# A change to a kernel

A Trainium2 kernel in raw Bass. Each change is traced through the code before it is run; then its result is given, and at the end why.

## The inputs

From the reference program:

~~~python
kernel_name = 'mk_gnn_preln_d4_gnn_r8_c6f7a5'
~~~

The reference program's inputs, by name, type and shape:

~~~text
x: float32 [6250, 96]
src: int32 [200000]
dst: int32 [200000]
edge_attr_32: float32 [200000, 32]
L0_gnn_W_in: float32 [96, 96]
L0_gnn_b_in: float32 [96]
L0_gnn_gcn_W: float32 [3, 96, 96]
L0_gnn_gcn_b: float32 [3, 96]
L0_gnn_W_out: float32 [96, 96]
L0_gnn_b_out: float32 [96]
L1_gnn_W1: float32 [96, 96]
L1_gnn_b1: float32 [96]
L1_gnn_a1: float32 [1]
L1_gnn_W2: float32 [96, 96]
L1_gnn_b2: float32 [96]
L2_gnn_mW1: float32 [128, 96]
L2_gnn_mb1: float32 [96]
L2_gnn_mW2: float32 [96, 96]
L2_gnn_mb2: float32 [96]
L2_gnn_gW1: float32 [128, 96]
L2_gnn_gb1: float32 [96]
L2_gnn_gW2: float32 [96, 1]
L2_gnn_gb2: float32 [1]
L2_gnn_uW1: float32 [192, 96]
L2_gnn_ub1: float32 [96]
L2_gnn_uW2: float32 [96, 96]
L2_gnn_ub2: float32 [96]
L2_gnn_ln_g: float32 [96]
L2_gnn_ln_b: float32 [96]
L3_gnn_qW: float32 [96, 96]
L3_gnn_kW: float32 [96, 96]
L3_gnn_vW: float32 [96, 96]
~~~

## The kernel

This version passes the check below. Parts that the changes do not touch are left out, as marked.

~~~python
from contextlib import ExitStack
import numpy as np
import concourse.bass as bass
from concourse import mybir
F32 = mybir.dt.float32
BF16 = mybir.dt.bfloat16
I32 = mybir.dt.int32
ALU = mybir.AluOpType
ACT = mybir.ActivationFunctionType
AX_X = mybir.AxisListType.X
N = 6250
EDGES = 200000
D = 96
# ... lines 14 to 16 left out
P = 128
TILES = -(-N // P)
NPAD = TILES * P
FULL = N // P
REST = N - FULL * P
GRP = 4
GROUPS = -(-TILES // GRP)
CH = P
U = 14
ITER = -(-EDGES // (CH * 2 * U))
STEPS = ITER * 2 * U
E = CH * STEPS
# ... lines 29 to 36 left out
MW = D + 1
# ... lines 38 to 45 left out
WIN = 3 * P
SETS = 7
GRPS = TILES * P // GD
QG = GRPS // SETS
PER = P // GD
ROW = 392
# ... lines 52 to 57 left out
GW = 3 * D
BIASES = ["L0_gnn_b_in", "L0_gnn_b_out", "L1_gnn_b1", "L1_gnn_b2", "L2_gnn_mb1", "L2_gnn_gb1", "L2_gnn_mb2",
          "L2_gnn_ub1", "L2_gnn_ub2", "L2_gnn_ln_g", "L2_gnn_ln_b"]
WEIGHTS = ["W_in_T", "gcn_T0", "gcn_T1", "gcn_T2", "W_out_T", "L1_gnn_W1", "L1_gnn_W2", "mW1_x", "gW1_x",
           "L2_gnn_mW2", "uW1_x", "uW1_a", "L2_gnn_uW2", "L3_gnn_qW", "L3_gnn_kW", "L3_gnn_vW"]
C_ID, C_TRI, C_IOTA = 0, P, 2 * P
C_BEFORE = C_IOTA + GRP * P
C_TRASH = C_BEFORE + P
C_GRP = C_TRASH + 1
C_BOUND = C_GRP + GROUPS
# ... lines 68 to 74 stand in the diff
SLOTS = 4
MT = 7
# ... lines 77 to 90 left out
def build(nc, x, src, dst, row_heads, src_rows, dst_rows, edge_t, consts, weights, bias, gcn_b, scalars, gate_w, mg_edge, qk_w, out):
    def dram(name, shape, dt=F32):
        return nc.dram_tensor(name, shape, dt, kind="Internal").ap()
    table = dram("table", (NPAD, D))
# ... lines 95 to 105 left out
    def by_tile(ap):
        return ap.rearrange("(t p) f -> p t f", p=P)
    with ExitStack() as ctx:
# ... lines 109 to 112 left out
        def sem(name):
            return ctx.enter_context(nc.semaphore(name))
        X = sb("X", [P, TILES, D])
        H = sb("H", [P, TILES, D])
        T = sb("T", [P, TILES, D])
        VA = sb("VA", [P, TILES * (D + AW)])
        V = VA[:, 0:TILES * D].rearrange("p (t f) -> p t f", t=TILES)
        AGG = VA[:, TILES * D:].rearrange("p (t f) -> p t f", t=TILES)
        KV = VA[:, 0:TILES * 2 * D].rearrange("p (t f) -> p t f", t=TILES)
        GA = sb("GA", [P, 2 * ROOM * (GW + 2 * D)])
        G = GA[:, 0:2 * U * GW].rearrange("p (h u f) -> p h u f", h=2, u=U)
# ... lines 124 to 133 left out
        flags = sb("flags", [CH, 4])
        flag = sb("flag", [P, 1], I32)
        small = sb("small", [CH, 4, U * HEADS])
        C = sb("C", [P, C_W])
        W = sb("W", [D, len(WEIGHTS), D])
        B = sb("B", [P, len(BIASES) + 3, D])
# ... lines 140 to 142 left out
        hT = sb("hT", [D, 2, GRP * P])
        deg = sb("deg", [P, TILES])
        dinv = sb("dinv", [P, TILES])
        has_in = sb("has_in", [P, TILES])
        ends = sb("ends", [P, TILES], I32)
        st = sb("st", [P, 5, TILES])
# ... lines 149 to 155 left out
        g_flat = G[:, :, :, :].rearrange("p h u f -> p (h u f)")
        a_flat = GA[:, 2 * U * GW:]
        lo_bits = [a_flat[0:CH, h * U * P // 2:(h + 1) * U * P // 2].bitcast(BF16).rearrange("p (u f) -> p u f", u=U)
                   for h in (0, 1)]
        hi_bits = [g_flat[0:CH, h * 1024:h * 1024 + U * 64 // 2].bitcast(BF16).rearrange("p (u f) -> p u f", u=U)
                   for h in (0, 1)]
# ... lines 162 to 168 stand in the diff
        t_flat = T[:, :, :].rearrange("p t f -> p (t f)")
# ... lines 170 to 175 left out
        found = sets(va, E // ROW, ROW).bitcast(I32)
        win_at = E // ROW + SETS * ROW
        win_d = sets(va, win_at, WIN).bitcast(I32)
# ... lines 179 to 201 left out
        row_f = s_flat[0:QG, SETS:2 * SETS]
        base_f = s_flat[0:QG, 2 * SETS:3 * SETS]
        row_i = s_flat[0:QG, 3 * SETS:4 * SETS].bitcast(I32)
        base_i = s_flat[0:QG, 4 * SETS:5 * SETS].bitcast(I32)
# ... lines 206 to 232 left out
        after = SLOTS * HEADS * SB
# ... lines 234 to 237 left out
        p_tr = [ps(f"p_tr{k}", [P, 512]) for k in (0, 1)]
        p_mm = [ps(f"p_mm{k}", [P, 512]) for k in (0, 1)]
        p_c = [*p_tr, *p_mm]
        p_four = ps("p_e", [P, 4, 512])
        p_e = [p_four[:, k, :] for k in range(4)]
# ... lines 243 to 250 left out
        inputs_landed = sem("inputs_landed")
# ... lines 252 to 254 left out
        flags_summed = sem("flags_summed")
# ... lines 256 to 265 stand in the diff
        nodes_landed = sem("nodes_landed")
# ... lines 267 to 277 left out
        bd_cleared = sem("bd_cleared")
# ... lines 279 to 283 left out
        onehot_ready = sem("onehot_ready")
# ... lines 285 to 292 stand in the diff
        product = sem("product")
        product_used = sem("product_used")
# ... lines 295 to 346 left out
        def wait(eng, s, v):
            if not isinstance(v, int) or v > 0:
                eng.wait_ge(s, v)
        def first(i):
# ... lines 351 to 365 left out
        def both_ways(eng, way):
            eng.wait_ge(flag_ready, 1)
# ... lines 368 to 380 left out
        def across(b):
            return min(SB, NPAD - b * SB)
        def tiles_of(b):
            return range(GRP * b, min(GRP * b + GRP, TILES))
        def width(n):
            return D if n < CONVS else MW if n == GATE else AW
        def wait_scattered(eng, n, i, h):
            if not first(i):
                for a in range(ACCS):
                    eng.wait_ge(scattered[n][a], i * (32 * acc_steps(a)) + 16 * acc_steps(a) * (h - 1))
# ... lines 391 to 397 stand in the diff
        def _(sp):
            def load(to, of):
                sp.dma_start(to, of).then_inc(inputs_landed, 16)
            sp.dma_start(heads_i, row_heads.unsqueeze(0).to_broadcast((QG, E // ROW))).then_inc(consts_landed, 16)
            sp.dma_start(C[:, :], consts).then_inc(consts_landed, 16)
            sp.dma_start(real_d, dst_c).then_inc(keys_landed, 16)
# ... lines 404 to 419 stand in the diff
                                 g_flat[:, 0:AROWS // P * AW]).then_inc(zeros_landed, 16)
            def put_tables(k, *tables):
                for g in range(GROUPS):
                    sp.wait_ge(table_ready, (k - 1) * GROUPS + g + 1)
                    group = slice(GRP * g, min(GRP * g + GRP, TILES))
                    for to, of in tables:
                        sp.dma_start(by_tile(to)[:, group, :], of[:, group, :]).then_inc(table_stored, 16)
# ... lines 427 to 451 left out
            def place_nodes():
                by_set = "(s q k) -> q s k"
                sp.wait_ge(nodes_counted, 1)
                sp.dma_start(node_deg.rearrange(by_set, s=SETS, k=GD), deg_n).then_inc(nodes_stored, 16)
                sp.dma_start(node_ends.rearrange(by_set, s=SETS, k=GD), ends_n).then_inc(nodes_stored, 16)
# ... lines 457 to 528 left out
            def put_out(k):
                sp.wait_ge(out_ready, k + 1)
                full = slice(GRP * k, min(GRP * k + GRP, FULL))
                if full.stop > full.start:
                    sp.dma_start(by_tile(out[0:FULL * P, :])[:, full, :], X[:, full, :]).then_inc(out_stored, 16)
            def attention():
# ... lines 535 to 540 left out
                sp.dma_start(out[FULL * P:N, :], X[0:REST, FULL, :]).then_inc(out_stored, 16)
                sp.wait_ge(out_stored, 16 * GROUPS)
            def way(fast):
# ... lines 544 to 568 left out
                for k, piece in enumerate(pieces):
                    sp.wait_ge(out_ready, k + 1)
                    full = slice(piece.start, min(piece.stop, FULL))
                    sp.dma_start(by_tile(out[0:FULL * P, :])[:, full, :], X[:, full, :]).then_inc(out_stored, 16)
                sp.dma_start(out[FULL * P:N, :], X[0:REST, FULL, :]).then_inc(out_stored, 16)
                sp.wait_ge(out_stored, 16 * (PIECES + 1))
            both_ways(sp, way)
        @block.gpsimd
        def _(pool):
# ... lines 578 to 589 stand in the diff
                pool.wait_ge(sources_landed, 16)
                pool.wait_ge(table_stored, 16 * GROUPS * 2)
                for k in range(2 * ITER):
                    wait(pool, hidden_ready, BANKS * (k - 1))
# ... lines 594 to 635 left out
            def attention():
                pool.wait_ge(gelu_wanted, 1)
                pool.memset(Vt, 0.0).then_inc(values_cleared, 1)
                pool.tensor_copy(ident_b, C[:, C_ID:C_ID + P]).then_inc(values_cleared, 1)
# ... lines 640 to 647 left out
            def way(fast):
                if fast:
# ... lines 650 to 655 stand in the diff
                    scatter_pass(GATE, CONVS + 2)
                    scatter_pass(ATTEND, CONVS + 4)
            both_ways(pool, way)
        @block.tensor
        def _(pe):
# ... lines 661 to 670 stand in the diff
                    pe.wait_ge(onehot_ready, i * 2 + (1 + h))
                    for j in range(U):
# ... lines 673 to 679 left out
                    count(i, 1)
# ... lines 681 to 686 stand in the diff
            def turn_lists():
                pe.wait_ge(lists_ready, 1)
                for k in range(2 * SETS):
                    wait(pe, lists_kept, k - 3)
# ... lines 691 to 694 left out
                pe.wait_ge(lists_kept, 2 * SETS)
            def count_pairs():
# ... lines 697 to 703 left out
                def count(d, b):
                    for g in range(PER):
# ... lines 706 to 711 left out
                        wait(pe, counts_moved, d * PER + (g + 1 - DEPTH))
                        for c in range(3):
                            r = (g * 3 + c) % (3 * DEPTH)
                            mm = pe.matmul(p_e[g % DEPTH][:, 0:KEYS], hot_lo[r], hot_key[r], start=c == 0, stop=c == 2)
                        mm.then_inc(counts_ready, 1)
# ... lines 717 to 727 stand in the diff
                    for t in range(GRP * g, min(GRP * g + GRP, TILES)):
                        o = (t - GRP * g) * P
                        mm = pe.transpose(p_tr[k % 2][0:D, o:o + P], h_in[:, t, 0:D], ident)
                    mm.then_inc(turned, 1)
                turn(0)
                for g in range(GROUPS):
                    if g + 1 < GROUPS:
                        turn(g + 1)
                    k = at["turn"] + g
                    pe.wait_ge(hT_ready, k + 1)
                    for tiles_in in bank_tiles(g, len(ws)):
                        wait(pe, product_used, at["mm"] - 1)
                        for j, t in enumerate(tiles_in):
                            o = t - GRP * g
                            mm = pe.matmul(p_mm[at["mm"] % 2][:, j * cols:(j + 1) * cols],
                                           hT[:, k % 2, o * P:(o + 1) * P], w_all, start=True, stop=True)
                        mm.then_inc(product, 1)
                        at["mm"] += 1
                at["turn"] += GROUPS
            def close():
                for g in range(GROUPS):
                    pe.wait_ge(open_ready, g + 1)
                    wait(pe, product_used, at["mm"] - 1)
# ... lines 751 to 754 left out
                    mm.then_inc(product, 1)
# ... lines 756 to 774 left out
            def edge_products(i, h):
                pe.wait_ge(edge_landed[h], i * 16 + 16)
                for g in range(UG):
                    wait(pe, edge_added, i * (2 * UG) + (h * UG + g - 1))
# ... lines 779 to 818 left out
            def dense_heads(h_in):
# ... lines 820 to 823 left out
                def turn(g):
                    k = at["turn"] + g
                    wait(pe, hT_ready, k - 1)
                    for t in tiles_of(g):
                        o = (t - GRP * g) * P
                        mm = pe.transpose(p_tr[k % 2][0:D, o:o + P], h_in[:, t, 0:D], ident)
                    mm.then_inc(turned, 1)
# ... lines 831 to 850 left out
            def attention():
                def mask(n):
# ... lines 853 to 856 left out
                    wait(pe, weighed, 2 * (n - 1))
# ... lines 858 to 862 left out
                def scores(n):
                    b, d = n // TILES, n % TILES
                    for e in (3, 0, 1, 2):
                        rows = slice(e * HW, (e + 1) * HW)
                        if e == 3:
                            wait(pe, exps_ready, 3 * (n - 1))
                            if b and d == LAG + 1:
                                pe.wait_ge(heads_used, b)
                        elif e != 1:
                            wait(pe, exps_ready, 3 * (n - 1) + 1 + e // 2)
                        to = p_e[e] if e < 3 else p_last[n % 2]
# ... lines 874 to 877 left out
                def values(n):
                    b, d = n // TILES, n % TILES
                    if d == 0:
                        wait(pe, heads_ready, b)
# ... lines 882 to 897 left out
                pe.wait_ge(product_used, at["mm"])
                pe.wait_ge(values_cleared, 3)
                steps = GROUPS * TILES
                for n in range(steps + LAG):
# ... lines 902 to 907 left out
                    if n < steps:
# ... lines 909 to 915 stand in the diff
                    elif n:
# ... lines 917 to 919 left out
                if fast:
# ... lines 921 to 929 stand in the diff
                convolution(3)
                dense(H, ["L1_gnn_W2"])
# ... lines 932 to 944 left out
                else:
                    dense(H, ["L3_gnn_qW", "L3_gnn_kW", "L3_gnn_vW"])
                    scatter_pass(ATTEND)
# ... lines 948 to 955 stand in the diff
                    act.wait_ge(lists_turned, k + 1)
                    act.activation(to.rearrange("p (q c) -> p c q", c=3),
                                   p_e[k % 4][:, 0:3 * QG].rearrange("p (c q) -> p c q", c=3), ACT.Copy
                                   ).then_inc(lists_kept, 1)
            def move_counts():
                def move(d, b):
                    to = blk[b].rearrange("p (s n) -> p s n", n=P)
# ... lines 963 to 967 left out
                    for g in range(PER):
                        act.wait_ge(counts_ready, d * PER + (g + 1))
                        act.activation(to[:, :, g * GD:(g + 1) * GD],
# ... lines 971 to 980 stand in the diff
                    group = slice(GRP * g, min(GRP * g + GRP, TILES))
                    act.activation(parts[:, group, 0, :], T[:, group, :], ACT.Copy).then_inc(cast_ready, 1)
                for g in range(GROUPS):
                    k = at["turn"]
                    act.wait_ge(turned, k + 1)
                    if g >= 2:
                        act.wait_ge(product, at["mm"] + products(g - 1, n_w))
                    cols = min(GRP, TILES - GRP * g) * P
                    act.activation(hT[:, k % 2, 0:cols], p_tr[k % 2][0:D, 0:cols], ACT.Copy).then_inc(hT_ready, 1)
                    at["turn"] += 1
                    if cast and g >= 2:
                        first_part(g - 2)
                if cast:
                    first_part(GROUPS - 2)
                    first_part(GROUPS - 1)
                at["mm"] += products(GROUPS, n_w)
            def gate(i, h, to):
                act.wait_ge(logit_ready, i * 2 + (1 + h))
                act.activation(to, small[:, 0, 0:U], ACT.Sigmoid, bias=sc[0:CH, 1:2]).then_inc(gate_ready, 1)
            def sum_pass():
                def body(i):
                    for h in (0, 1):
                        wait(act, sums_ready[h], i)
# ... lines 1004 to 1031 left out
            def dense_heads():
                for g in range(GROUPS):
                    k = at["turn"]
                    act.wait_ge(turned, k + 1)
                    if g >= 2:
                        act.wait_ge(product, at["mm"] + g - 1)
                    act.activation(hT[:, k % 2, 0:across(g)], p_tr[k % 2][0:D, 0:across(g)], ACT.Copy
                                   ).then_inc(hT_ready, 1)
# ... lines 1040 to 1044 left out
            def attention():
                for b in range(GROUPS):
                    for n in range(TILES * b, TILES * (b + 1)):
                        e = slot[n % SLOTS][:, :, 0:across(b)]
                        act.wait_ge(scores_ready, 2 * n + 1)
                        wait(act, summed, n - SLOTS + 1)
                        act.activation(e[:, 0:2, :], p_pair[:, :, 0:across(b)], ACT.Exp).then_inc(exps_ready, 1)
                        act.wait_ge(scores_ready, 2 * n + 2)
                        act.activation(e[:, 2, :], p_e[2][:, 0:across(b)], ACT.Exp).then_inc(exps_ready, 1)
                        act.activation(e[:, 3, :], p_last[n % 2][:, 0:across(b)], ACT.Exp).then_inc(exps_ready, 1)
# ... lines 1055 to 1057 left out
            def move_heads(b):
                act.wait_ge(summed, TILES * (b + 1))
                if b >= 2:
                    act.wait_ge(heads_turned, b - 1)
# ... lines 1062 to 1068 stand in the diff
                    elif n == 0:
                        move_counts()
# ... lines 1071 to 1078 stand in the diff
                dense()
                root()
                dense(cast=fast)
# ... lines 1082 to 1095 left out
                act.activation(T[:, :, :], T[:, :, :], ACT.Gelu).then_inc(gelu_nodes, 1)
# ... lines 1097 to 1107 left out
        def _(dve):
# ... lines 1109 to 1113 left out
            def bias_index(name):
                return BIASES.index(name) if name in BIASES else len(BIASES) + int(name)
            def per_feature(name):
# ... lines 1117 to 1124 stand in the diff
            dve.drain()
            dve.tensor_reduce(rank, below, AX_X, ALU.add)
# ... lines 1127 to 1133 stand in the diff
                              key_d[:, LAGS + 1:wide], ALU.is_equal)
            dve.drain()
            dve.tensor_reduce(flags[:, 0:1], t_flat[0:CH, 0:wide - 1], AX_X, ALU.max)
# ... lines 1137 to 1143 stand in the diff
            dve.tensor_reduce(rank, below_row, AX_X, ALU.add)
            dve.drain()
            dve.scalar_tensor_tensor(out=base_f, in0=row_f, scalar=float(ROW), in1=rank, op0=ALU.mult, op1=ALU.add)
# ... lines 1147 to 1153 stand in the diff
                              ALU.is_equal)
            dve.tensor_copy(lastg[:, 0:1], real_d[:, STEPS - 1:STEPS])
            dve.drain()
            dve.tensor_scalar(lastg[:, 1:GROUPS], C[0:CH, C_GRP + 1:C_GRP + GROUPS], lastg[:, 0:1], -1.0,
                              ALU.subtract, ALU.mult)
# ... lines 1159 to 1165 stand in the diff
            dve.tensor_scalar(place, place, float(GD), 1.0, ALU.min, ALU.add)
            dve.drain()
# ... lines 1168 to 1176 left out
            dve.tensor_scalar(ends_n, place_ends, -1.0, 0.0, ALU.add, ALU.max).then_inc(nodes_counted, 1)
            dve.tensor_reduce(flags[0:QG, 3:4], deg_n.rearrange("p s k -> p (s k)"), AX_X, ALU.add)
# ... lines 1179 to 1185 stand in the diff
                dve.tensor_single_scalar(lo_i, win_s, P - 1, ALU.bitwise_and)
                dve.tensor_single_scalar(hi_i, win_s, 7, ALU.arith_shift_right)
# ... lines 1188 to 1193 left out
            def mark_pairs(bias_name, finish):
# ... lines 1195 to 1197 left out
                def mark(d, b):
# ... lines 1199 to 1203 left out
                    for g in range(PER):
                        if g % 2 == 0:
                            wait(dve, counts_ready, d * PER + (g + 2 - DEPTH))
# ... lines 1207 to 1218 left out
                dve.wait_ge(lists_kept, 2 * SETS)
# ... lines 1220 to 1239 stand in the diff
                dve.drain()
                rsqrt(1.0)
                dve.tensor_copy(dinv[:, :], st[:, 2, :])
            def degrees():
                dve.wait_ge(zeros_landed, 16 * ACCS)
                dve.wait_ge(sources_found, 16 * SETS)
                dve.tensor_single_scalar(dst_hi.bitcast(I32), real_d, 7, ALU.arith_shift_right)
                dve.tensor_single_scalar(dst_lo.bitcast(I32), real_d, P - 1, ALU.bitwise_and)
# ... lines 1248 to 1265 left out
                dve.tensor_copy(deg[:, :], p_e[0][:, 0:TILES]).then_inc(deg_ready, 1)
                dve.drain()
                invert_degrees()
                dve.wait_ge(cum_ready, 1)
                dve.tensor_copy(st[:, 4, :], p_mm[1][:, 0:TILES])
                dve.memset(st[:, 0, :], 1.0)
                dve.drain()
                dve.tensor_tensor_scan(st[:, 3, :], st[:, 0, :], st[:, 4, :], 0.0, ALU.mult, ALU.add)
                dve.drain()
                dve.tensor_tensor(st[:, 3, :], st[:, 3, :], st[:, 4, :], ALU.subtract)
                dve.drain()
                dve.tensor_tensor(st[:, 3, :], st[:, 3, :], p_mm[0][:, 0:TILES], ALU.add)
                dve.drain()
                dve.tensor_scalar(ends[:, :], st[:, 3, :], -1.0, 0.0, ALU.add, ALU.max)
                dve.drain()
            def moments(to, of, tmp, one):
                def pair(ap):
                    return ap.unsqueeze(2).to_broadcast([P, ap.shape[1], D])
# ... lines 1284 to 1295 left out
            def norm(to, of, tmp, relu=False, centred=False):
                if not centred:
                    moments(to, of, tmp, slice(0, TILES))
                rsqrt(1e-5)
                if relu:
                    dve.scalar_tensor_tensor(out=to[:, :, :], in0=to[:, :, :], scalar=0.0, in1=per_node(st[:, 2, :]),
                                             op0=ALU.max, op1=ALU.mult).then_inc(nodes_ready, 1)
                else:
                    dve.tensor_tensor(to[:, :, :], to[:, :, :], per_node(st[:, 2, :]), ALU.mult)
                dve.drain()
# ... lines 1306 to 1314 left out
            def dense(tos, ready=False, biases=None, factor=None, base=None, table=False,
                      split=None):
                if ready:
                    dve.sem_inc(nodes_ready, 1)
                for g in range(GROUPS):
                    for tiles_in in bank_tiles(g, len(tos)):
                        dve.wait_ge(product, at["mm"] + 1)
                        n_t = len(tiles_in)
                        group = slice(tiles_in.start, tiles_in.stop)
                        held = p_mm[at["mm"] % 2][:, 0:n_t * len(tos) * D].rearrange(
                            "p (t k f) -> p t k f", t=n_t, k=len(tos))
                        for k, to in enumerate(tos):
                            rows = held[:, :, k, :]
                            to = to[:, group, 0:D]
                            if biases:
                                bias_row = B[:, bias_index(biases[k]), :].unsqueeze(1).to_broadcast([P, n_t, D])
                                op = dve.tensor_tensor(to, rows, bias_row, ALU.add)
                            elif factor is not None:
                                op = dve.tensor_tensor(to, rows, factor[:, group].unsqueeze(2).to_broadcast(
                                    [P, n_t, D]), ALU.mult)
                            elif base is not None:
                                op = dve.tensor_tensor(to, rows, base[:, group, :], ALU.add)
                            else:
                                op = dve.tensor_copy(to, rows)
                        op.then_inc(product_used, 1)
                        at["mm"] += 1
                    if table:
                        dve.drain()
                        dve.sem_inc(table_ready, 1)
                    if split is not None and g:
                        split_group(g - 1, split)
                if split is not None:
                    split_group(GROUPS - 1, split)
                dve.drain()
# ... lines 1349 to 1392 left out
            def sum_pass():
# ... lines 1394 to 1417 left out
                for g in range(GROUPS):
                    if g + 1 < GROUPS:
                        open_nodes(g + 1)
                    n_t = min(GRP, TILES - GRP * g)
                    to = AGG[:, GRP * g:GRP * g + n_t, 0:MW]
# ... lines 1423 to 1427 left out
                    dve.tensor_tensor(to, to, p_mm[at["mm"] % 2][:, 0:n_t * MW].rearrange("p (t f) -> p t f", t=n_t),
                                      ALU.add).then_inc(product_used, 1)
# ... lines 1430 to 1476 left out
            def scatter_pass(n):
# ... lines 1478 to 1503 left out
                if n < ATTEND:
                    dve.memset(g_flat, 0.0).then_inc(zeros_wanted, 1)
            def dense_heads():
                dve.wait_ge(values_cleared, 3)
                for g in range(GROUPS):
                    n_t = len(tiles_of(g))
# ... lines 1510 to 1512 left out
                    dve.wait_ge(product, at["mm"] + 1)
                    dve.tensor_copy(Vt[:, GRP * g:GRP * g + n_t, :, 0:DH],
                                    p_mm[at["mm"] % 2][:, 0:n_t * D].rearrange("p (t e f) -> p t e f", t=n_t, e=HEADS)
                                    ).then_inc(product_used, 1)
                    at["mm"] += 1
            def finish_heads(b):
                n_t = len(tiles_of(b))
# ... lines 1520 to 1531 left out
                dve.tensor_tensor(of, of, done_t[:, 0:n_t, :], ALU.add).then_inc(out_ready, 1)
            def attention():
                for b in range(GROUPS):
                    for n in range(TILES * b, TILES * (b + 1)):
                        dve.wait_ge(mask_ready, n + 1)
                        for pair in (0, 1):
                            e = slot[n % SLOTS][:, 2 * pair:2 * pair + 2, 0:across(b)]
                            dve.wait_ge(clipped, 2 * n + pair + 1)
                            dve.tensor_tensor(e, e, p_mm[n % 2][:, 0:across(b)].unsqueeze(1).to_broadcast(
                                [P, 2, across(b)]), ALU.mult).then_inc(weighed, 1)
                        if b and n % TILES == LAG - 1:
# ... lines 1543 to 1549 stand in the diff
                        if n:
                            adjacency(n, bias_name, finish)
# ... lines 1552 to 1561 left out
                    finish(slice(0, TILES), T)
                def add_to_x(of):
                    dve.tensor_tensor(X[:, :, :], X[:, :, :], of, ALU.add)
# ... lines 1565 to 1578 stand in the diff
                def relu_step(of, tmp):
                    dve.scalar_tensor_tensor(out=H[:, of, :], in0=AGG[:, of, 0:D], scalar=0.0, in1=H[:, of, :],
                                             op0=ALU.max, op1=ALU.add)
                for n in range(3):
                    convolution(n, str(n), relu_step)
                    dve.drain()
                    dve.sem_inc(nodes_ready, 1)
# ... lines 1586 to 1594 left out
                dve.sem_inc(nodes_ready, 1)
# ... lines 1596 to 1615 left out
                dve.sem_inc(nodes_ready, 1)
# ... lines 1617 to 1640 left out
def kernel(**inputs):
# ... lines 1642 to 1651 left out
    src, dst = (np.concatenate([a[k], pads]) for k in ("src", "dst"))
# ... lines 1653 to 1678 left out
~~~

## The check

Each version is built for the chip and then run in the instruction-level simulator with its race detector on. The run must end, and the outputs must be finite and agree with the reference within bounds. A version can fail by a data race, a semaphore race, a deadlock, NaN or inf, wrong values, a read of memory that it has not written, or a refusal by the build. The simulator fills memory that was never written with NaN and refuses most reads of bytes that still belong to an earlier tile.

## Change 1, to the kernel above

~~~diff
--- before.py
+++ after.py
@@ -68,7 +68,7 @@
 C_W = C_BOUND + SETS
 CONVS = 5
 GATE, ATTEND = CONVS, CONVS + 1
-FAST_STAGES = 13
+FAST_STAGES = 12
 HW = 32
 SB = GRP * P
 LAG = 3
@@ -162,7 +162,8 @@
         h_flat = H[:, :, :].rearrange("p t f -> p (t f)")
         v_flat = V[:, :, :].rearrange("p t f -> p (t f)")
         wide = STEPS + 2 * LAGS
-        key_d = h_flat[0:CH, 0:wide].bitcast(I32)
+        key_d = a_flat[0:CH, SETS * WIN:SETS * WIN + wide].bitcast(I32)
+        normed = g_flat[:, 0:TILES * D].rearrange("p (t f) -> p t f", t=TILES)
         real_d = key_d[:, LAGS:LAGS + STEPS]
         r_flat = R[:, :, :, :].rearrange("p h u f -> p (h u f)")
         va = VA[:, :]
@@ -256,10 +257,9 @@
         flag_ready = sem("flag_ready")
         cleared = sem("cleared")
         consts_landed = sem("consts_landed")
-        rows_wanted = sem("rows_wanted")
-        rows_found = sem("rows_found")
-        windows_wanted = sem("windows_wanted")
-        windows_found = sem("windows_found")
+        nodes_in = sem("nodes_in")
+        finds_wanted = sem("finds_wanted")
+        dst_found = sem("dst_found")
         sources_found = sem("sources_found")
         nodes_counted = sem("nodes_counted")
         nodes_stored = sem("nodes_stored")
@@ -285,8 +285,8 @@
         onehot_used = sem("onehot_used")
         deg_ready = sem("deg_ready")
         cum_ready = sem("cum_ready")
-        root_wanted = sem("root_wanted")
-        root_ready = sem("root_ready")
+        stats_wanted = sem("stats_wanted")
+        stats_ready = sem("stats_ready")
         nodes_ready = sem("nodes_ready")
         turned = sem("turned")
         hT_ready = sem("hT_ready")
@@ -391,7 +391,8 @@
         pieces = [slice(TILES * k // PIECES, TILES * (k + 1) // PIECES) for k in range(PIECES)]
         at_batch = lambda i, h: bass.ds(i * (2 * U) + U * h, U)
         src_c, dst_c = (v.rearrange("(p s) -> p s", p=CH) for v in (src, dst))
-        n_inputs = 11
+        n_inputs = 9
+        stats_first = 3
         def stores(d, b):
             return 16 * (d // 2) if isinstance(d, int) else d * 8 + (-8 * b)
         @block.sync
@@ -404,16 +405,16 @@
             sp.wait_ge(keys_cleared, 2)
             sp.dma_start(key_d[1:CH, 0:LAGS], dst_c[0:CH - 1, STEPS - LAGS:STEPS]).then_inc(keys_landed, 16)
             sp.dma_start(key_d[0:CH - 1, LAGS + STEPS:wide], dst_c[1:CH, 0:LAGS]).then_inc(keys_landed, 16)
+            sp.wait_ge(bd_cleared, 2)
+            sp.dma_start(X[:, 0:FULL, :], by_tile(x[0:FULL * P, :])).then_inc(nodes_in, 16)
+            sp.dma_start(X[0:REST, FULL, :], x[FULL * P:N, :]).then_inc(nodes_in, 16)
             load(W[:, :, :], weights.rearrange("n i o -> i n o"))
             load(B[:, 0:len(BIASES), :], bias.unsqueeze(0).to_broadcast((P, len(BIASES), D)))
             load(B[:, len(BIASES):, :], gcn_b.unsqueeze(0).to_broadcast((P, 3, D)))
             load(gw2[:, :], gate_w.unsqueeze(0).to_broadcast((P, D)))
             load(sc[:, :], scalars.unsqueeze(0).to_broadcast((P, 2)))
-            sp.wait_ge(bd_cleared, 2)
             for a in range(EG):
                 load(BD[a * ED:(a + 1) * ED, a, :, :], mg_edge)
-            load(X[:, 0:FULL, :], by_tile(x[0:FULL * P, :]))
-            load(X[0:REST, FULL, :], x[FULL * P:N, :])
             def clear_sums():
                 for a in range(ACCS):
                     sp.dma_start(acc_d[a].rearrange("(p t) f -> p (t f)", p=P),
@@ -578,12 +579,12 @@
             def gather(to, of, at, s):
                 pool.indirect_dma_start(out=to, out_offset=None, in_=of,
                                         in_offset=bass.IndirectOffsetOnAxis(ap=at, axis=0)).then_inc(s, 16)
-            pool.wait_ge(rows_wanted, 1)
+            pool.wait_ge(finds_wanted, 1)
             for k in range(SETS):
-                gather(found[:, k, :], dst.rearrange("(r c) -> r c", c=ROW), row_i[:, k:k + 1], rows_found)
-            pool.wait_ge(windows_wanted, 1)
+                gather(found[:, k, :], dst.rearrange("(r c) -> r c", c=ROW), row_i[:, k:k + 1], dst_found)
+            pool.wait_ge(finds_wanted, 2)
             for k in range(SETS):
-                gather(win_d[:, k, :], dst.unsqueeze(1), base_i[:, k:k + 1], windows_found)
+                gather(win_d[:, k, :], dst.unsqueeze(1), base_i[:, k:k + 1], dst_found)
             for k in range(SETS):
                 gather(win_s[:, k, :], src.unsqueeze(1), base_i[:, k:k + 1], sources_found)
             def sum_pass():
@@ -650,6 +651,7 @@
                     sum_pass()
                     attention()
                 else:
+                    pool.wait_ge(hT_ready, GROUPS)
                     pool.memset(g_flat, 0.0).then_inc(cleared, 1)
                     for n in range(CONVS):
                         scatter_pass(n, n + 1)
@@ -661,10 +663,34 @@
             pe.wait_ge(inputs_landed, 16 * n_inputs)
             pe.wait_ge(consts_landed, 32)
             ident = C[:, C_ID:C_ID + P]
+            at = {}
+            def first_layer():
+                pe.wait_ge(nodes_ready, 1)
+                def turn(g):
+                    wait(pe, hT_ready, g - 1)
+                    for t in tiles_of(g):
+                        o = (t - GRP * g) * P
+                        mm = pe.transpose(p_tr[g % 2][0:D, o:o + P], normed[:, t, :], ident)
+                    mm.then_inc(turned, 1)
+                turn(0)
+                for g in range(GROUPS):
+                    if g + 1 < GROUPS:
+                        turn(g + 1)
+                    n_t = len(tiles_of(g))
+                    wait(pe, product_used, g - 1)
+                    to = p_mm[g % 2][:, 0:n_t * D]
+                    pe.matmul(to.rearrange("p (t f) -> p t f", t=n_t), C[0:1, C_TRI:C_TRI + P],
+                              B[0:1, BIASES.index("L0_gnn_b_in"), :].unsqueeze(1).to_broadcast([1, n_t, D]),
+                              start=True, stop=False)
+                    pe.wait_ge(hT_ready, g + 1)
+                    for o in range(n_t):
+                        mm = pe.matmul(to[:, o * D:(o + 1) * D], hT[:, g % 2, o * P:(o + 1) * P],
+                                       W[:, WEIGHTS.index("W_in_T"), :], start=False, stop=o == n_t - 1)
+                    mm.then_inc(product, 1)
+            first_layer()
             pe.wait_ge(flags_ready, 1)
-            pe.matmul(p_mm[0][:, 0:1], C[0:CH, C_TRI + P - 1:C_TRI + P].to_broadcast((CH, P)), flags[:, 2:3],
+            pe.matmul(p_e[3][:, 0:1], C[0:CH, C_TRI + P - 1:C_TRI + P].to_broadcast((CH, P)), flags[:, 2:3],
                       start=True, stop=True).then_inc(flags_summed, 1)
-            at = {}
             def degrees():
                 counts = p_e[0][:, 0:TILES]
                 def count(i, h, first=False, last=False):
@@ -681,6 +707,7 @@
                 count(ITER - 1, 0)
                 count(ITER - 1, 1, last=True)
                 pe.wait_ge(deg_ready, 1)
+                pe.wait_ge(product_used, GROUPS)
                 pe.matmul(p_mm[0][:, 0:TILES], C[:, C_TRI:C_TRI + P], deg[:, :], start=True, stop=True)
                 pe.matmul(p_mm[1][:, 0:TILES], C[:, C_TRI + P - 1:C_TRI + P].to_broadcast((P, P)), deg[:, :],
                           start=True, stop=True).then_inc(cum_ready, 1)
@@ -717,11 +744,14 @@
                 tiles(pe, count, 0)
                 pe.wait_ge(counts_moved, TILES * PER)
                 conv(TILES - 1, (TILES - 1) % 2, range(TILES))
-            def dense(h_in, ws):
+            def dense(h_in, ws, first=False):
                 w_0, cols = WEIGHTS.index(ws[0]), len(ws) * D
                 w_all = W[:, w_0:w_0 + len(ws), :].rearrange("p n f -> p (n f)")
-                at["stage"] += 1
-                pe.wait_ge(nodes_ready, at["stage"])
+                if first:
+                    pe.wait_ge(product_used, GROUPS)
+                else:
+                    at["stage"] += 1
+                    pe.wait_ge(nodes_ready, at["stage"])
                 def turn(g):
                     k = at["turn"] + g
                     wait(pe, hT_ready, k - 1)
@@ -909,7 +939,7 @@
                         mask(n)
                 turn_heads(GROUPS - 1, steps + LAG)
             def way(fast):
-                at.update(turn=0, mm=0, stage=0)
+                at.update(turn=GROUPS, mm=GROUPS, stage=1)
                 def convolution(n):
                     if not fast:
                         scatter_pass(n)
@@ -921,9 +951,8 @@
                     turn_lists()
                 else:
                     degrees()
-                dense(H, ["W_in_T"])
                 for n in range(3):
-                    dense(H, [f"gcn_T{n}"])
+                    dense(H, [f"gcn_T{n}"], first=n == 0)
                     convolution(n)
                 dense(H, ["W_out_T"])
                 dense(H, ["L1_gnn_W1"])
@@ -948,8 +977,44 @@
             both_ways(pe, way)
         @block.scalar
         def _(act):
-            act.wait_ge(inputs_landed, 16 * n_inputs)
             at = {}
+            def root():
+                at["root"] += 1
+                act.wait_ge(stats_wanted, at["root"])
+                act.activation(st[:, 1, :], st[:, 0, :], ACT.Sqrt).then_inc(stats_ready, 1)
+            def norm_nodes():
+                act.wait_ge(stats_wanted, 1)
+                for t in range(TILES):
+                    op = act.activation(normed[:, t, :], X[:, t, :], ACT.Square, bias=st[:, 3, t:t + 1],
+                                        accum_out=st[:, 0, t:t + 1])
+                op.then_inc(stats_ready, 1)
+                at.update(root=1)
+                root()
+                act.wait_ge(stats_wanted, 3)
+                for t in range(TILES):
+                    op = act.activation(normed[:, t, :], X[:, t, :], ACT.Relu, bias=st[:, 4, t:t + 1],
+                                        scale=st[:, 2, t:t + 1])
+                    if t == 0:
+                        op.then_inc(stats_ready, 1)
+                op.then_inc(nodes_ready, 1)
+            def first_layer():
+                def turn(g):
+                    act.wait_ge(turned, g + 1)
+                    if g >= 2:
+                        act.wait_ge(product, g - 1)
+                    act.activation(hT[:, g % 2, 0:across(g)], p_tr[g % 2][0:D, 0:across(g)], ACT.Copy
+                                   ).then_inc(hT_ready, 1)
+                turn(0)
+                for g in range(GROUPS):
+                    if g + 1 < GROUPS:
+                        turn(g + 1)
+                    n_t = len(tiles_of(g))
+                    act.wait_ge(product, g + 1)
+                    act.activation(H[:, GRP * g:GRP * g + n_t, :],
+                                   p_mm[g % 2][:, 0:n_t * D].rearrange("p (t f) -> p t f", t=n_t), ACT.Relu
+                                   ).then_inc(product_used, 1)
+            norm_nodes()
+            first_layer()
             def keep_lists():
                 for k in range(2 * SETS):
                     to = (lo_t, keys_t)[k % 2][:, k // 2 * 3 * QG:(k // 2 + 1) * 3 * QG]
@@ -971,10 +1036,6 @@
                                        p_e[g % DEPTH][:, 0:KEYS].rearrange("p (s n) -> p s n", n=GD), ACT.Copy
                                        ).then_inc(counts_moved, 1)
                 tiles(act, move, 0)
-            def root():
-                at["root"] += 1
-                act.wait_ge(root_wanted, at["root"])
-                act.activation(st[:, 1, :], st[:, 0, :], ACT.Sqrt).then_inc(root_ready, 1)
             def dense(n_w=1, cast=False):
                 def first_part(g):
                     act.wait_ge(product_used, at["mm"] + g + 1)
@@ -1062,7 +1123,7 @@
                 act.activation(accT[b % 2][:, 0:across(b)], p_sums[:, 0:across(b)], ACT.Copy
                                ).then_inc(heads_ready, 1)
             def way(fast):
-                at.update(turn=0, mm=0, root=0)
+                at.update(turn=GROUPS, mm=GROUPS, root=stats_first)
                 def convolution(n):
                     if not fast:
                         scatter_pass(n)
@@ -1071,8 +1132,6 @@
                 if fast:
                     keep_lists()
                 root()
-                root()
-                dense()
                 for n in range(3):
                     dense(cast=fast)
                     convolution(n)
@@ -1117,8 +1176,8 @@
                 return B[:, bias_index(name), :].unsqueeze(1).to_broadcast(nodes)
             dve.memset(key_d[:, 0:LAGS], -1).then_inc(keys_cleared, 1)
             dve.memset(key_d[:, LAGS + STEPS:wide], 1 << 30).then_inc(keys_cleared, 1)
+            dve.memset(X[:, FULL, :], 0.0).then_inc(bd_cleared, 1)
             dve.memset(BD[:, :, :, :], 0.0).then_inc(bd_cleared, 1)
-            dve.memset(X[:, FULL, :], 0.0).then_inc(bd_cleared, 1)
             dve.wait_ge(consts_landed, 32)
             for k in range(SETS):
                 dve.tensor_scalar(below[:, k, :], heads_i, bounds[:, k:k + 1], None, ALU.is_lt)
@@ -1127,7 +1186,7 @@
             dve.drain()
             dve.tensor_scalar(row_f, rank, -1.0, 0.0, ALU.add, ALU.max)
             dve.drain()
-            dve.tensor_copy(row_i, row_f).then_inc(rows_wanted, 1)
+            dve.tensor_copy(row_i, row_f).then_inc(finds_wanted, 1)
             dve.wait_ge(keys_landed, 16 * 3)
             dve.tensor_tensor(t_flat[0:CH, 0:wide - 1], key_d[:, 0:wide - 1], key_d[:, 1:wide], ALU.is_gt)
             dve.tensor_tensor(t_flat[0:CH, wide:2 * wide - LAGS - 1], key_d[:, 0:wide - LAGS - 1],
@@ -1137,7 +1196,11 @@
             dve.tensor_reduce(flags[:, 1:2], t_flat[0:CH, wide:2 * wide - LAGS - 1], AX_X, ALU.max)
             dve.drain()
             dve.tensor_tensor(flags[:, 2:3], flags[:, 0:1], flags[:, 1:2], ALU.add)
-            dve.wait_ge(rows_found, 16 * SETS)
+            dve.wait_ge(nodes_in, 32)
+            dve.tensor_reduce(st[:, 3, :], X[:, :, :], AX_X, ALU.add)
+            dve.drain()
+            dve.tensor_scalar(st[:, 3, :], st[:, 3, :], -1.0 / D, None, ALU.mult).then_inc(stats_wanted, 1)
+            dve.wait_ge(dst_found, 16 * SETS)
             for k in range(SETS):
                 dve.tensor_scalar(below_row[:, k, :], found[:, k, :], bounds[:, k:k + 1], None, ALU.is_lt)
             dve.drain()
@@ -1147,7 +1210,7 @@
             dve.drain()
             dve.tensor_scalar(base_f, base_f, float(E - WIN), None, ALU.min)
             dve.drain()
-            dve.tensor_copy(base_i, base_f).then_inc(windows_wanted, 1)
+            dve.tensor_copy(base_i, base_f).then_inc(finds_wanted, 1)
             dve.tensor_tensor(keep[:, 1:STEPS], real_d[:, 1:STEPS], real_d[:, 0:STEPS - 1], ALU.is_equal)
             dve.memset(keep[:, 0:1], 0.0)
             dve.tensor_tensor(open_c[:, :], key_d[:, LAGS + STEPS:LAGS + STEPS + 1], real_d[:, STEPS - 1:STEPS],
@@ -1159,7 +1222,27 @@
             dve.tensor_copy(iota_lo, C[:, C_IOTA:C_IOTA + P])
             dve.tensor_copy(iota_key.rearrange("p (s n) -> p s n", n=GD),
                             C[:, C_IOTA:C_IOTA + KSTEP * TILES].rearrange("p (s n) -> p s n", n=KSTEP)[:, :, 1:GD + 1])
-            dve.wait_ge(windows_found, 16 * SETS)
+            def rsqrt(plus):
+                at["root"] += 1
+                dve.tensor_scalar(st[:, 0, :], st[:, 0, :], plus, None, ALU.add).then_inc(stats_wanted, 1)
+                dve.wait_ge(stats_ready, at["root"])
+                dve.reciprocal(st[:, 2, :], st[:, 1, :])
+                dve.drain()
+                dve.tensor_tensor(st[:, 1, :], st[:, 2, :], st[:, 2, :], ALU.mult)
+                dve.drain()
+                dve.tensor_tensor(st[:, 1, :], st[:, 1, :], st[:, 0, :], ALU.mult)
+                dve.drain()
+                dve.tensor_scalar(st[:, 1, :], st[:, 1, :], -0.5, 1.5, ALU.mult, ALU.add)
+                dve.drain()
+                dve.tensor_tensor(st[:, 2, :], st[:, 2, :], st[:, 1, :], ALU.mult)
+                dve.drain()
+            dve.wait_ge(stats_ready, 1)
+            at.update(root=1)
+            dve.tensor_scalar(st[:, 0, :], st[:, 0, :], 1.0 / D, None, ALU.mult)
+            dve.drain()
+            rsqrt(1e-5)
+            dve.tensor_tensor(st[:, 4, :], st[:, 3, :], st[:, 2, :], ALU.mult).then_inc(stats_wanted, 1)
+            dve.wait_ge(dst_found, 32 * SETS)
             for k in range(SETS):
                 dve.tensor_scalar(place[:, k, :], win_d[:, k, :], bounds[:, k:k + 1], -1.0, ALU.subtract, ALU.max)
             dve.drain()
@@ -1179,7 +1262,7 @@
             dve.drain()
             dve.tensor_tensor(flags[0:QG, 2:3], flags[0:QG, 2:3], flags[0:QG, 3:4], ALU.subtract).then_inc(flags_ready, 1)
             dve.wait_ge(flags_summed, 1)
-            dve.tensor_scalar(flag[:, :], p_mm[0][:, 0:1], float(E), None, ALU.add).then_inc(flag_ready, 1)
+            dve.tensor_scalar(flag[:, :], p_e[3][:, 0:1], float(E), None, ALU.add).then_inc(flag_ready, 1)
             dve.wait_ge(inputs_landed, 16 * n_inputs)
             def prepare_lists():
                 dve.wait_ge(sources_found, 16 * SETS)
@@ -1220,20 +1303,6 @@
                 tiles(dve, mark, 0)
                 finished(TILES - 2, TILES % 2)
                 finished(TILES - 1, 1 - TILES % 2)
-            def rsqrt(plus):
-                at["root"] += 1
-                dve.tensor_scalar(st[:, 0, :], st[:, 0, :], plus, None, ALU.add).then_inc(root_wanted, 1)
-                dve.wait_ge(root_ready, at["root"])
-                dve.reciprocal(st[:, 2, :], st[:, 1, :])
-                dve.drain()
-                dve.tensor_tensor(st[:, 1, :], st[:, 2, :], st[:, 2, :], ALU.mult)
-                dve.drain()
-                dve.tensor_tensor(st[:, 1, :], st[:, 1, :], st[:, 0, :], ALU.mult)
-                dve.drain()
-                dve.tensor_scalar(st[:, 1, :], st[:, 1, :], -0.5, 1.5, ALU.mult, ALU.add)
-                dve.drain()
-                dve.tensor_tensor(st[:, 2, :], st[:, 2, :], st[:, 1, :], ALU.mult)
-                dve.drain()
             def invert_degrees():
                 dve.tensor_copy(st[:, 0, :], deg[:, :])
                 dve.tensor_scalar(has_in[:, :], deg[:, :], 0.0, None, ALU.is_gt)
@@ -1543,7 +1612,7 @@
                             finish_heads(b - 1)
                 finish_heads(GROUPS - 1)
             def way(fast):
-                at.update(mm=0, root=0, table=0)
+                at.update(mm=GROUPS, root=stats_first, table=0)
                 def convolution(n, bias_name, finish):
                     dense([T], factor=dinv, table=not fast, split=n if fast else None)
                     if fast:
@@ -1565,14 +1634,10 @@
                     dve.drain()
                 if fast:
                     prepare_lists()
-                    norm(H, X, T, relu=True)
                     dve.wait_ge(nodes_landed, 32)
                     invert_degrees()
                 else:
                     degrees()
-                    norm(H, X, T, relu=True)
-                dense([T], biases=["L0_gnn_b_in"])
-                dve.tensor_scalar(H[:, :, :], T[:, :, :], 0.0, None, ALU.max).then_inc(nodes_ready, 1)
                 if not fast:
                     add_feature(X[:, :, :], "L0_gnn_b_out")
                     dve.memset(R[:, :, :, :], 0.0)
~~~

### Trace

1. Inventory, in diff order.
 - `FAST_STAGES` goes from 13 to 12.
 - `key_d` moves from `h_flat` to `a_flat` at column `SETS*WIN`; `normed` is a view of `g_flat`.
 - `finds_wanted`/`dst_found` merge two semaphore pairs, `stats_*` replaces `root_*`, and `nodes_in` is new.
 - `n_inputs` goes to 9 and the X loads move earlier.
 - Pool waits `hT_ready` before its `g_flat` memset.
 - PE gains `first_layer`, flags move to `p_e[3]`, `degrees` waits `product_used`, and `dense` gains `first`.
 - ACT loses its `inputs_landed` wait and gains `norm_nodes` and `first_layer`.
 - DVE reorders memsets, computes the mean and rsqrt early, and drops its norm and first dense.

2. Input counts. The loads are W, B, B, gw2, sc and EG of BD. The old 11 included two X loads, so EG = 4, and 5+4 = 9. X counts on `nodes_in`, and DVE waits 32 before reading X. `sp.wait_ge(bd_cleared, 2)` still covers both memsets. This agrees.

3. `dst_found`. Seven row gathers give 112. The window gathers follow `finds_wanted` 2, which DVE raises only after `dst_found` >= 112. Window increments therefore cannot fill the first wait, and the second waits 224. `finds_wanted` has one incrementing engine. No mixing.

4. Stats handshake. DVE raises `stats_wanted` to 1 after the mean. The last ACT Square raises `stats_ready` to 1. DVE scales, `rsqrt` sets root 2 and raises 2; ACT's root waits 2, and Sqrt raises `stats_ready` to 2. DVE writes `st[:,4]` and raises 3; the first Relu raises `stats_ready` to 3. Both sides then use `stats_first = 3`, so the next root is 4. The drain inside `rsqrt` precedes the `st[:,4]` product. Is `st[:,2]` rewritten while Relu reads it? The next write follows `stats_ready` 4, after all the Relus on ACT's FIFO. Values: Relu(x*rstd - mean*rstd) equals the old max(0)*rstd.

5. Bias in PSUM. `C[0:1, C_TRI:C_TRI+P]` must be ones. Column P-1 of that block serves elsewhere as ones over all partitions, and the block forms prefix sums, so it is the inclusive triangle and row 0 is all ones. The bias matmul starts over n_t*96 = 384 columns, inside one bank. It sets the written bits, and the start=False matmuls add. The Trainium skill's PSUM page gives that rule for a set bit. Only one start is issued per group per bank.

6. First-layer loop, GROUPS = 13. g=0: transposes go to p_tr[0], hT_ready 1, p_mm[0], product 1, and ACT's Relu into H gives product_used 1. g=2: turn waits hT_ready 1, ACT waits product 1 before reusing hT[0], and PE waits product_used 1. g=12: one tile (49 = 12*4+1), product 13, product_used 13. No cycle: PE turns g+1 before waiting on g, and ACT does likewise.

7. Counters afterwards. PE and ACT start at turn=13, mm=13; DVE at mm=13. The first gcn turn has k=13, waits hT_ready 12 and writes p_tr[1], whose last user was k=11. ACT writes hT[1] after having waited product 13 itself. PE stage is 1; convolution 0 raises `nodes_ready` to 2, and the second gcn dense waits 2. One stage fewer matches `FAST_STAGES` 12. The second engine's `product_used` and `nodes_ready` increments come only after PE saw the first engine's.

8. `normed` lifetime. It takes 49*96 = 4704 of `g_flat`'s 2*14*288 = 8064 columns. Pool's memset waits hT_ready 13, so all transposes have completed. DVE passes `flags_summed`, issued by PE after `first_layer`, before either way starts; later DVE writers of `g_flat` are behind it.

9. `key_d`: columns 2688 up to 2688+1568+2*LAGS of `a_flat`. `lo_bits` ends at 2*896 = 1792, so there is no overlap. The other names in `a_flat` or `h_flat` are in omitted lines; on printed lines nothing collides. H is written by ACT before the flag is known, which is why the move is needed.

10. ACT without `inputs_landed`: gate reads `sc`, but after `logit_ready`. PE waited for the inputs before any transpose, and ACT waits `turned`. Covered.

11. Flag bank. PE writes `p_e[3]` and DVE reads it before `flag_ready`; PE waits that in `both_ways` before `p_e` is reused. Closed. Deadlock check: DVE raises `stats_wanted` 3 before `flags_ready`, so PE reaches the flags matmul.

12. Slow way. `degrees` on PE ends with prefix matmuls into p_mm[0] and p_mm[1] and `cum_ready`. DVE then reads `p_mm[1]`, later `p_mm[0]`. Formerly the next dense waited `nodes_ready`, raised after those reads. Now `dense(first=True)` waits only `product_used` 13, already met. Its first matmul goes to p_mm[13 % 2] = p_mm[1] after hT_ready 14. ACT gives that after root 4, which DVE requests in `invert_degrees`, before waiting `cum_ready`. So nothing printed orders DVE's read before PE's overwrite: an unordered pair, on this way only.

13. Fast way, same place. DVE runs `prepare_lists`, waits `nodes_landed`, and inverts degrees; it reads no p_mm before the dense product. `turn_lists` uses p_e banks and waits `lists_kept`. dense(first) reads H, complete by product_used 13. DVE's `dinv` is its own. The overwrite in step 12 has no counterpart here.

14. Which way runs depends on the data. The flag tests ascending `dst` and a bounded run length, and a separate path is built for it. The input generator is omitted, but the fast path's sizing around these edges suggests the inputs meet it. The simulator's race detector sees executed instructions; the slow way is a fallback.

15. Weighing. The only fault found is the p_mm[1] overwrite on the fallback, met only if the flag sends the run there. On the fast way the riskiest new access is ACT's early write of H with normed in `g_flat`. It is closed by `pe.wait_ge(product_used, GROUPS)` for H and by the `flags_summed` order for `normed`. The forecast is a pass, with a data race as the main alternative.

Verdict before the run: it passes the check (chance of passing: 62 in 100).

### Result

The version failed with a data race.

~~~text
RaceCondition: Single-core race (core 0)
READ(dinv) without proper synchronization with prior op WRITE(dinv) which is DVE instruction #92, but this READ is only synchronized with DVE instructions through #91.
Prior Instruction I-37162 : DVE TensorCopy out=[dt.float32@dinv_set:[[49, 128], [1, 49]]] in=[dt.float32@st_set+98:[[245, 128], [1, 49]]] 
Current Instruction I-37164 : DVE TensorTensor wait:S[product]>=14 out=[dt.float32@T_set:[[4704, 128], [1, 384]]] in=[dt.float32@p_mm1_set:[[512, 128], [1, 384]], dt.float32@dinv_set:[[49, 128], [1, 4], [0, 96]]] op=AluOpType.mult  update:S[product_used]++1
  Fil
~~~

## Trying a fix

DVE instruction #92 is `dve.tensor_copy(dinv[:, :], st[:, 2, :])`, the last line of `invert_degrees`. The current instruction, which waits for `product` >= 14, is the first multiply by `dinv` in `dense([T], factor=dinv, ...)`. DVE is known complete only through #91. The cut last line adds nothing usable. Change 1 removed the fast way's `norm` call and the first `dense`, whose trailing drain covered the copy; `product` 14 comes from PE, which never waited for it. A drain inside `invert_degrees` serves every caller. The removed DVE work also ordered the slow way's reads of `p_mm` before PE's overwrite, the gap in step 12. `deg_ready` 2, raised after those reads and awaited at the end of PE's `degrees`, restores that order.

~~~diff
--- before.py
+++ after.py
@@ -712,4 +712,5 @@
                 pe.matmul(p_mm[1][:, 0:TILES], C[:, C_TRI + P - 1:C_TRI + P].to_broadcast((P, P)), deg[:, :],
                           start=True, stop=True).then_inc(cum_ready, 1)
+                pe.wait_ge(deg_ready, 2)
             def turn_lists():
                 pe.wait_ge(lists_ready, 1)
@@ -1310,4 +1311,5 @@
                 rsqrt(1.0)
                 dve.tensor_copy(dinv[:, :], st[:, 2, :])
+                dve.drain()
             def degrees():
                 dve.wait_ge(zeros_landed, 16 * ACCS)
@@ -1348,4 +1350,5 @@
                 dve.tensor_scalar(ends[:, :], st[:, 3, :], -1.0, 0.0, ALU.add, ALU.max)
                 dve.drain()
+                dve.sem_inc(deg_ready, 1)
             def moments(to, of, tmp, one):
                 def pair(ap):
~~~

The drain completes the write of `dinv` before any multiply reads it. The second `deg_ready` increment follows the first on DVE with drains between them, so the wait for 1 stays sound. PE has already raised `cum_ready` when it waits for 2, and ACT's root needs nothing further from PE, so no cycle forms. The remaining risk is a later fault hidden by this early stop, most likely an overlap in left-out views of `H`, `g_flat` or `a_flat`. A pass is likely. Chance of passing: 82 in 100.

The patched version passed the check.

The pass confirms that `dve.drain()` cures the reported race; the patched version was not run on a chip. The second `deg_ready` increment and its wait close the slow way's `p_mm` gap by the printed lines, but no run tested them alone. The reported race is on the fast way, since on the slow way a drain already stands between the copy and the multiply, and no printed result shows that the slow way was run. Only the `p_mm` matmuls need the order, so on the slow way the wait could stand after `turn(0)`; it must not be placed there for both ways, because on the printed lines only `degrees` raises `deg_ready`.

## Why change 1 failed

The Trainium skill's VectorE page decides it: the pipeline flush does not make a same-engine read-after-write safe; here the read needed a wait that covers the copy or an explicit drain. Before the change, the `L0_gnn_b_in` dense with its trailing drain and the H `tensor_scalar` stood between. On a chip the order is equally unsupported; the page measured stale tails and per-partition scalars, while this first read takes the first four columns as a broadcast tensor, so actual damage is unclear.

The trace in hindsight. Step 13 went wrong: "DVE's `dinv` is its own." It assumed that program order on one engine makes a write visible to the next op. Listing the neighbours of the deleted dense and H `tensor_scalar` would have shown the copy and the read next to each other.

Step 12's slow-way overwrite of `p_mm[1]` rests on printed lines: `dense(first=True)` waits only `product_used`, and root 4 is requested before `cum_ready` is awaited. No run reported it as a failure; the patched version closes it with `deg_ready` 2, which DVE raises after both reads. Step 12 understated it in naming only bank 1: the next group, at mm = 14, waits `product_used` >= 13, which is already met, so its write to `p_mm[0]` was not ordered after DVE's later read of that bank either. Step 15 then called the `p_mm[1]` overwrite the only fault found.

To carry over. When a change deletes work between two VectorE calls, check each helper's last write against the first read that now follows it: a wait on another engine's semaphore does not cover that write unless the increment is itself ordered after the write's completion, directly or through other engines.
